# A change to a kernel

A Trainium2 kernel in raw Bass. Each change is traced through the code before it is run; then its result is given, and at the end why.

## The inputs

The reference program's inputs, by name, type and shape:

~~~text
x: float32 [4096, 64]
adj: int32 [4096, 4096]
L0_gnn_W: float32 [64, 64]
L0_gnn_a: float32 [128, 1]
L1_gnn_weight_w: float32 [64, 64]
L1_gnn_weight_a: float32 [128, 1]
L1_gnn_bias: float32 [64]
L2_gnn_W: float32 [64, 64]
L2_gnn_a: float32 [128, 1]
L3_gnn_W: float32 [64, 64]
L3_gnn_a: float32 [128, 1]
~~~

## The kernel

This version passes the check below. Parts that the changes do not touch are left out, as marked.

~~~python
from contextlib import ExitStack
import numpy as np
import concourse.bass as bass
from concourse import mybir
ALU = mybir.AluOpType
ACT = mybir.ActivationFunctionType
AX = mybir.AxisListType.X
F32 = mybir.dt.float32
F16 = mybir.dt.float16
BF16 = mybir.dt.bfloat16
I32 = mybir.dt.int32
P = 128
N = 4096
F = 64
TILES = N // P
LAYERS = 4
ALPHA = [0.2, 0.01, 0.2, 0.01]
ELU = [True, False, True, True]
BIAS_LAYER = 1
EPS = 1e-5
MASKED = -1e30
FLOOR = -1e20
BITS = 16
WORDS = N // BITS
WORDS_C = P // BITS
TCOL = F
SCOL = F + 1
WX = F + 2
UNIT = 64
UNITS = [24, 11, 9, 8, 7, 7, 6, 6] + [5] * 4 + [4] * 12 + [3] * 8
ROOM = [96] + [16] * 19 + [8] * 12
_UBASE = [sum(UNITS[:k]) for k in range(TILES + 1)]
OFFSET = [_UBASE[k] * UNIT % P for k in range(TILES)]
FIRST = [_UBASE[k] * UNIT // P for k in range(TILES + 1)]
CHUNKS = [-(-(OFFSET[k] + UNITS[k] * UNIT) // P) for k in range(TILES)]
PLACE = [sum(CHUNKS[:k]) for k in range(TILES + 1)]
NCH = FIRST[TILES]
assert _UBASE[TILES] * UNIT % P == 0
MAXC = max(CHUNKS)
MAXR = max(ROOM)
TILES_OF_CHUNK = [[k for k in range(TILES) if FIRST[k] <= c < FIRST[k] + CHUNKS[k]] for c in range(NCH)]
OWN = [sum(1 for t in TILES_OF_CHUNK if t[0] == k) for k in range(TILES)]
CENTER = N // 2
BATCHES = [(0, 1), (1, 3)] + [(k, 4) for k in range(4, TILES - 4, 4)] + [(TILES - 4, 2), (TILES - 2, 2)]
BMAX = 4
PART = 16
PART_ROOM = 24
LANES = max(ROOM) // PART
for _k, _n in BATCHES:
    assert len(set(ROOM[_k:_k + _n])) == 1 and OFFSET[_k] == 0
MAXB = max(n * ROOM[k] for k, n in BATCHES)
MAXBC = max(sum(CHUNKS[k:k + n]) for k, n in BATCHES)
CODE_BANKS = 3
GATHER_START = 3
GATHER_SHARE = 4
GROUP = 4
GROUPS = TILES // GROUP
SEG = 4
SEGS = []
for _k in range(TILES):
    for _c in range(0, CHUNKS[_k], SEG):
        SEGS.append((_k, _c, min(SEG, CHUNKS[_k] - _c)))
NSEG = len(SEGS)
SEG0 = [min(q for q in range(NSEG) if SEGS[q][0] == k) for k in range(TILES)]
SEGN = [sum(1 for s in SEGS if s[0] == k) for k in range(TILES)]
GROUP_END = [SEG0[g * GROUP + GROUP - 1] + SEGN[g * GROUP + GROUP - 1] for g in range(GROUPS)]
RING = 12
TRING = 8
LAG = {"spread": 0, "slope": 1, "mask": 2, "exp": 2, "turn": 3, "copy_turned": 4, "aggregate": 4,
       "combine": 5, "elu": 6, "center": 7, "rstd": 8, "scale": 10, "turn_x": 11, "copy_x": 12,
       "project": 14, "copy_wh": 15, "own": 15}
ROUNDS = TILES + max(LAG.values())
def tile_of(stage, i):
    k = i - LAG[stage]
    return k if 0 <= k < TILES else None
def segs(k):
    return () if k is None else range(SEG0[k], SEG0[k] + SEGN[k])
def group_of(stage, i):
    k = i - LAG[stage]
    return k // GROUP if 0 <= k < TILES and k % GROUP == GROUP - 1 else None
CONST_WIDTHS = [P, P, P, WORDS_C + 1, NCH, MAXR, BITS, TILES, 2 * TILES]
def pieces(b):
    k0, n = BATCHES[b]
    per = 512 // (ROOM[k0] + 1)
    total = FIRST[k0 + n] - FIRST[k0]
    return [(c, min(per, total - c)) for c in range(0, total, per)]
PIECE0 = [sum(len(pieces(j)) for j in range(b)) for b in range(len(BATCHES) + 1)]
def gat_kernel(nc, x_in, adj, adj_t, weights, bias, consts, out):
    with ExitStack() as ctx:
        def sb(name, shape, dt):
            return ctx.enter_context(nc.sbuf_tensor(name, shape, dt))
        def bank(name):
            return ctx.enter_context(nc.psum_tensor(name, [P, 512], F32))
        def sem(name):
            return ctx.enter_context(nc.semaphore(name))
        table = [nc.dram_tensor(f"table{l}", [N, WX], F32, kind="Internal").ap() for l in range(LAYERS)]
        packed = sb("packed", [P, sum(CONST_WIDTHS)], F32)
        ident, ones, before_f, packer_f, slot_col, room_row, bit_next, half_less, limits_row = [
            packed[:, sum(CONST_WIDTHS[:i]):sum(CONST_WIDTHS[:i + 1])] for i in range(len(CONST_WIDTHS))]
        limits = limits_row.rearrange("p (a k) -> p a k", a=2)
        before = sb("before", [P, P], BF16)
# ... lines 102 to 112 left out
        bias_sb = sb("bias_sb", [P, F], F32)
        x = sb("x", [P, TILES, F], F32)
        wh = sb("wh", [P, TILES, WX], F32)
        xt = sb("xt", [F, 2, GROUP * P], F32)
# ... lines 117 to 142 left out
        lonely = sb("lonely", [P, TILES], F32)
# ... lines 144 to 152 left out
        seg_sum = sb("seg_sum", [P, NSEG], F32)
        sloped_own = sb("sloped_own", [P, TILES], F32)
        row_max = sb("row_max", [P, TILES], F32)
        neg_max = sb("neg_max", [P, TILES], F32)
        den = sb("den", [P, GROUP], F32)
        num, res, low, elow = [key[:, i // 2, 2 * (i % 2):2 * (i % 2) + 2, :].rearrange(
            "p a (j f) -> p a j f", j=GROUP) for i in range(4)]
        lone_rows = arena[:, 3, 0:TILES * F].bitcast(F32).rearrange("p (k f) -> p k f", k=TILES)
        stats = sb("stats", [P, GROUP, 6], F32)
        mean_var = sb("mean_var", [P, 2, GROUP, 2], F32)
        stat = sb("stat", [P, 2, GROUP], F32)
        var = sb("var", [P, 2, GROUP], F32)
        rstd = sb("rstd", [P, 2, GROUP], F32)
# ... lines 166 to 172 left out
        agg_ps = banks[4:6]
        xt_ps = wh_ps = banks[7]
# ... lines 175 to 206 left out
        x_made = sem("x_made")
# ... lines 208 to 210 left out
        wh_copied = sem("wh_copied")
        written = sem("written")
# ... lines 213 to 216 left out
        slope_made = sem("slope_made")
# ... lines 218 to 223 left out
        aggregated = sem("aggregated")
        agg_read = sem("agg_read")
        den_made = sem("den_made")
        res_made = sem("res_made")
        low_made = sem("low_made")
        elow_made = sem("elow_made")
        var_made = sem("var_made")
        ln_made = sem("ln_made")
        rstd_made = sem("rstd_made")
        stored = sem("stored")
# ... lines 234 to 252 left out
        NLOAD = 4
        block = ctx.enter_context(nc.Block())
        tab_v = [t.rearrange("(p k) f -> p k f", p=P) for t in table]
        def tcol_wide(ap):
            return ap.broadcast_to([P, P])
        @block.sync
        def _(sp):
            sp.dma_start(wx[:, :, :], weights).then_inc(loaded, 16)
            sp.dma_start(packed[:, :], consts["packed"]).then_inc(loaded, 16)
            sp.dma_start(fix_f[:, :], consts["fix"]).then_inc(loaded, 16)
            sp.dma_start(bit_mask[:, :], consts["bit_mask"]).then_inc(loaded, 16)
            for k in range(TILES):
                if k >= 3:
                    sp.wait_ge(mask_made, k - 2)
                sp.dma_start(arena[:, k % 3, :], adj_t[k]).then_inc(adj_loaded[k % 3], 16)
                if k == 0:
                    sp.dma_start(x[:, :, :], x_in).then_inc(x_loaded, 16)
                    sp.dma_start(slot_row[:, :], consts["slot_row"]).then_inc(slots_loaded, 16)
                    sp.dma_start(bias_sb[:, :], bias.rearrange("(o f) -> o f", o=1).broadcast_to([P, F])).then_inc(
                        slots_loaded, 16)
            sp.wait_ge(flag_made, 1)
            over_flag = sp.value_load(flag[0:1, 0:1], min_val=0, max_val=1)
            with sp.If(over_flag == 0):
                for l in range(LAYERS):
                    for g in range(GROUPS):
                        if l < LAYERS - 1:
                            n = (l + 1) * GROUPS + g
                            sp.wait_ge(wh_copied, n + 1)
                            sp.dma_start(tab_v[l + 1][:, g * GROUP:(g + 1) * GROUP, :],
                                         wh[:, g * GROUP:(g + 1) * GROUP, :]).then_inc(written, 16)
                        else:
                            sp.wait_ge(x_made, l * GROUPS + g + 1)
                            sp.dma_start(out[:, g * GROUP:(g + 1) * GROUP, :],
                                         x[:, g * GROUP:(g + 1) * GROUP, :]).then_inc(stored, 16)
                sp.wait_ge(stored, 16 * GROUPS)
                sp.wait_ge(written, 16 * (1 + (LAYERS - 1) * GROUPS))
            with sp.Else():
                for l in range(LAYERS):
                    with sp.Fori(0, TILES) as k:
                        sp.wait_ge(d_x, l * TILES + k + 1)
                        sp.dma_start(arena[:, 0, :], adj[bass.ts(k, P), :]).then_inc(d_adj, 16)
                sp.wait_ge(d_x, LAYERS * TILES + 1)
                sp.dma_start(out, x[:, :, :]).then_inc(stored, 16)
                sp.wait_ge(stored, 16)
                sp.wait_ge(written, 16)
        @block.gpsimd
        def _(pool):
            def slot_rows(b):
                k0, n = BATCHES[b]
                if b >= 1:
                    pool.wait_ge(penalty_made, b)
                    pool.wait_ge(list_made, PIECE0[b])
                for k in range(k0, k0 + n):
                    at, w = (PLACE[k] - PLACE[k0]) * P, CHUNKS[k] * P
                    pool.wait_ge(signed, k + 1)
                    nc.gpsimd.tensor_tensor(inrow[:, at:at + w], begun[:, at:at + w], ended[:, at:at + w],
                                            ALU.subtract).then_inc(slots_made, 1)
            def columns(b):
                k0, n = BATCHES[b]
                places = n * ROOM[k0]
                wide = [P, places, BITS]
                pool.wait_ge(word_made, b + 1)
                nc.gpsimd.tensor_copy(word_f[:, 0:places], word[:, 0:places]).then_inc(word_turned, 1)
                pool.wait_ge(word_turned, b + 1)
                if b >= 1:
                    pool.wait_ge(col_used, b)
                nc.gpsimd.tensor_tensor(colv[:, 0:places * BITS].rearrange("p (r b) -> p r b", b=BITS),
                                        word_f[:, 0:places].unsqueeze(2).broadcast_to(wide),
                                        bit_next[:, :].unsqueeze(1).broadcast_to(wide), ALU.add).then_inc(col_made, 1)
            def gather(l, k, c):
                pool.indirect_dma_start(
                    out=xg[:, c, :], out_offset=None, in_=table[l][:, :],
                    in_offset=bass.IndirectOffsetOnAxis(ap=index[:, c:c + 1], axis=0),
                ).then_inc(gathered[k], 16)
            def gather_some(count, made):
                for c in range(started[0], min(started[0] + count, FIRST[BATCHES[made][0]] if made < len(BATCHES) else NCH)):
                    k = TILES_OF_CHUNK[c][0]
                    b = [b for b, (k0, n) in enumerate(BATCHES) if k0 <= k < k0 + n][0]
                    if started[0] == 0 or c == FIRST[BATCHES[b][0]]:
                        pool.wait_ge(index_made, b + 1)
                    gather(0, k, c)
                    started[0] += 1
            started = [0]
            pool.wait_ge(loaded, 16 * NLOAD)
            for b in range(len(BATCHES)):
                if b == GATHER_START:
                    pool.wait_ge(written, 16)
                if b >= 1:
                    slot_rows(b - 1)
# ... lines 342 to 346 left out
            gather_some(NCH, len(BATCHES))
            pool.wait_ge(flag_made, 1)
            over_flag = pool.value_load(flag[0:1, 0:1], min_val=0, max_val=1)
            with pool.If(over_flag == 0):
                for l in range(1, LAYERS):
                    pool.wait_ge(written, 16 * (1 + l * GROUPS))
                    for k in range(TILES):
                        if k % GROUP == 0:
                            pool.wait_ge(aggregated, (l - 1) * NSEG + GROUP_END[k // GROUP])
                        for c in range(FIRST[k] + CHUNKS[k] - OWN[k], FIRST[k] + CHUNKS[k]):
                            gather(l, k, c)
            with pool.Else():
                for k in range(TILES):
                    pool.wait_ge(gathered[k], 16 * OWN[k])
        @block.tensor
        def _(pe):
            def turn_rows(n, g, bank_free):
                if n >= 1:
                    pe.wait_ge(bank_free, n)
                for j in range(GROUP):
                    t = nc.tensor.transpose(xt_ps[0:F, j * P:(j + 1) * P], x[:, g * GROUP + j, :], ident[:, :])
                t.then_inc(xt_made, 1)
            def project_rows(n, l, dst=wh_ps):
                pe.wait_ge(xt_copied, n + 1)
                if n >= 1:
                    pe.wait_ge(wh_copied, n)
                for j in range(GROUP):
                    t = nc.tensor.matmul(dst[:, j * WX:(j + 1) * WX], xt[:, n % 2, j * P:(j + 1) * P],
                                         wx[:, l, :], start=True, stop=True)
                t.then_inc(wh_made, 1)
            def sum_rows(l):
                pe.wait_ge(xt_copied, (l + 1) * GROUPS)
                pe.wait_ge(wh_copied, (l + 1) * GROUPS)
                for g in range(GROUPS):
                    t = nc.tensor.matmul(wh_ps[:, 0:F], xsum[:, g:g + 1].broadcast_to([F, P]), wx[:, l, 0:F],
                                         start=(g == 0), stop=(g == GROUPS - 1))
                t.then_inc(sum_made, 1)
            pe.wait_ge(loaded, 16 * NLOAD)
            for l in range(LAYERS):
                if l >= 1:
                    pe.wait_ge(wx_copied, l)
                nc.tensor.transpose(xt_ps[0:F, 0:F], wx[:, l, 0:F], ident[0:F, 0:F]).then_inc(wt_done, 1)
                pe.wait_ge(wt_copied, l + 1)
                nc.tensor.matmul(wh_ps[0:F, 0:2], wt[:, :], wx[:, l, F:WX], start=True, stop=True).then_inc(wa_done, 1)
            pe.wait_ge(wx_copied, LAYERS)
            pe.wait_ge(cast_made, 1)
            def pack(k):
                pe.wait_ge(mask_made, k + 1)
                if k >= CODE_BANKS:
                    pe.wait_ge(codes_read, k - CODE_BANKS + 1)
                codes = codes_ps[k % CODE_BANKS]
                w = WORDS_C + 1
                nc.tensor.matmul(codes[:, 0:TILES * w], ones_b[0:3, :], fix[:, :], start=True, stop=False)
                for c in range(TILES):
                    t = nc.tensor.matmul(codes[:, c * w:(c + 1) * w], masks[:, k % 2, c * P:(c + 1) * P],
                                         packer[:, :], start=False, stop=(c == TILES - 1))
                t.then_inc(codes_made, 1)
            def first_slots(b):
                pe.wait_ge(deg_made, b + 1)
                nc.tensor.matmul(off_ps[:, 0:BATCHES[b][1]], before[:, :], degb[:, 0:BATCHES[b][1]],
                                 start=True, stop=True).then_inc(off_made, 1)
# ... lines 408 to 444 left out
            with pe.If(over_flag == 0):
                def spread(l, q):
# ... lines 447 to 450 left out
                    if n >= len(score_ps):
                        pe.wait_ge(masked, n - len(score_ps) + 1)
                    c1 = FIRST[k] + c0
                    at = (PLACE[k] + c0) * P
# ... lines 455 to 461 left out
                def turn(l, q):
                    k, c0, m = SEGS[q]
                    n = l * NSEG + q
                    pe.wait_ge(exped, n + 1)
                    if n >= 2:
                        pe.wait_ge(turned_copied, n - 1)
                    for c in range(m):
                        t = nc.tensor.transpose(turned_ps[n % 2][:, c * P:(c + 1) * P],
                                                score[:, n % RING, c * P:(c + 1) * P], ident[:, :])
                    t.then_inc(turned, 1)
                def aggregate(l, q):
                    k, c0, m = SEGS[q]
                    n = l * NSEG + q
                    ng = l * GROUPS + k // GROUP
                    if k % GROUP == 0 and c0 == 0 and ng >= 2:
                        pe.wait_ge(agg_read, ng - 1)
                    pe.wait_ge(turned_copied, n + 1)
                    for c in range(m):
                        t = nc.tensor.matmul(agg_ps[ng % 2][:, (k % GROUP) * F:(k % GROUP + 1) * F],
                                             slots_t[:, n % TRING, c * P:(c + 1) * P],
                                             xg[:, FIRST[k] + c0 + c, 0:F],
                                             start=(c0 + c == 0), stop=(c0 + c == CHUNKS[k] - 1))
                    t.then_inc(aggregated, 1)
                for l in range(LAYERS):
                    if l >= 1:
                        sum_rows(l)
                    for i in range(ROUNDS):
# ... lines 489 to 496 left out
                        if g is not None and l < LAYERS - 1:
                            pe.wait_ge(x_made, l * GROUPS + g + 1)
                            if g == 0:
                                pe.wait_ge(sum_copied, l + 1)
# ... lines 501 to 503 left out
            with pe.Else():
                for l in range(LAYERS):
                    if l > 0:
                        pe.wait_ge(d_x, l * TILES + 1)
                        for g in range(GROUPS):
                            turn_rows(l * GROUPS + g, g, wh_copied)
                            project_rows(l * GROUPS + g, l)
                    pe.wait_ge(wh_copied, (l + 1) * GROUPS)
                    for k in range(TILES):
                        n = l * TILES + k
                        if n >= 2:
                            pe.wait_ge(d_trow_copied, n - 1)
                        nc.tensor.transpose(banks[2 + n % 2][:, 0:P], tcol_wide(wh[:, k, TCOL:TCOL + 1]),
                                            ident[:, :]).then_inc(d_trow, 1)
                    with pe.Fori(0, TILES) as k:
                        pe.wait_ge(d_exp, l * TILES + k + 1)
# ... lines 520 to 530 left out
                            if c4 == TILES // 4 - 1:
                                t.then_inc(d_agg, 1)
        @block.scalar
        def _(sc):
            def copy_wh(n, g, src=wh_ps):
                sc.wait_ge(wh_made, n + 1)
                nc.scalar.copy(wh[:, g * GROUP:(g + 1) * GROUP, :],
                               src[:, 0:GROUP * WX].rearrange("p (j f) -> p j f", j=GROUP)).then_inc(wh_copied, 1)
            def copy_xt(n):
                sc.wait_ge(xt_made, n + 1)
                if n >= 2:
                    sc.wait_ge(wh_made, n - 1)
                nc.scalar.activation(xt[:, n % 2, :], xt_ps[0:F, :], ACT.Copy,
                                     accum_out=xsum[:, n % GROUPS:n % GROUPS + 1]).then_inc(xt_copied, 1)
            def estimate_rstd(h, n, scale, asked, logged, answered, count):
                sc.wait_ge(asked, count)
                nc.scalar.activation(rstd[:, h, 0:n], var[:, h, 0:n], ACT.Ln, scale=scale).then_inc(logged, 1)
                sc.wait_ge(logged, count)
                nc.scalar.activation(rstd[:, h, 0:n], rstd[:, h, 0:n], ACT.Exp, scale=-0.5).then_inc(answered, 1)
            nc.scalar.preload_act_table_set("natural_log_exp_and_others")
            for l in range(LAYERS):
                sc.wait_ge(wt_done, l + 1)
                if l >= 1:
                    sc.wait_ge(wa_done, l)
                nc.scalar.copy(wt[:, :], xt_ps[0:F, 0:F]).then_inc(wt_copied, 1)
            def make_mask(k):
                sc.wait_ge(adj_loaded[k % 3], 16 * (k // 3 + 1))
                if k >= 2:
                    sc.wait_ge(codes_made, k - 1)
                nc.scalar.activation(masks[:, k % 2, :], arena[:, k % 3, :], ACT.Sign, bias=half[:, :]).then_inc(mask_made, 1)
# ... lines 561 to 573 left out
            for b in range(len(BATCHES) + 1):
                if b < len(BATCHES):
                    k0, n = BATCHES[b]
                    for k in range(k0, k0 + n):
# ... lines 578 to 582 left out
                        if k == GROUPS + 1:
                            sc.wait_ge(wh_copied, GROUPS)
                            sc.dma_start(tab_v[0], wh[:, :, :]).then_inc(written, 16)
                if b >= 1:
                    slot_signs(b - 1)
            sc.wait_ge(flag_made, 1)
            over_flag = sc.value_load(flag[0:1, 0:1], min_val=0, max_val=1)
            with sc.If(over_flag == 0):
                def slope(l, q):
                    k, c0, m = SEGS[q]
                    n = l * NSEG + q
                    sc.wait_ge(score_made, n + 1)
                    if n >= RING:
                        sc.wait_ge(turned, n - RING + 1)
                    if k % GROUP == 0 and c0 == 0:
                        sc.wait_ge(slope_made, l * GROUPS + k // GROUP + 1)
                    nc.scalar.activation(score[:, n % RING, 0:m * P], score_ps[n % len(score_ps)][:, 0:m * P], ACT.Relu,
                                         bias=sloped_own[:, k:k + 1], scale=ALPHA[l] - 1.0).then_inc(sloped, 1)
                def exponentials(l, q):
                    k, c0, m = SEGS[q]
                    n = l * NSEG + q
                    sc.wait_ge(max_made, l * TILES + k + 1)
                    s = score[:, n % RING, 0:m * P]
                    nc.scalar.activation(s, s, ACT.Exp, bias=neg_max[:, k:k + 1],
                                         accum_out=seg_sum[:, q:q + 1]).then_inc(exped, 1)
                def copy_turned(l, q):
                    k, c0, m = SEGS[q]
                    n = l * NSEG + q
                    sc.wait_ge(turned, n + 1)
                    if n >= TRING:
                        sc.wait_ge(aggregated, n - TRING + 1)
                    nc.scalar.copy(slots_t[:, n % TRING, 0:m * P], turned_ps[n % 2][:, 0:m * P]).then_inc(turned_copied, 1)
                def elu_part(l, g):
                    sc.wait_ge(agg_read, l * GROUPS + g + 1)
                    nc.scalar.activation(elow[:, g % 2, :, :], num[:, g % 2, :, :], ACT.Exp).then_inc(elow_made, 1)
                for l in range(LAYERS):
                    for i in range(ROUNDS):
                        for q in segs(tile_of("copy_turned", i)):
                            copy_turned(l, q)
                        g = group_of("copy_wh", i)
                        if g is not None and l < LAYERS - 1:
                            copy_wh((l + 1) * GROUPS + g, g)
                        g = group_of("copy_x", i)
                        if g is not None and l < LAYERS - 1:
                            copy_xt((l + 1) * GROUPS + g)
                        for q in segs(tile_of("slope", i)):
                            slope(l, q)
                        g = group_of("rstd", i)
                        if g is not None:
                            estimate_rstd(g % 2, GROUP, -2.0, var_made, ln_made, rstd_made, l * GROUPS + g + 1)
                        g = group_of("elu", i)
                        if g is not None and ELU[l]:
                            elu_part(l, g)
                        for q in segs(tile_of("exp", i)):
                            exponentials(l, q)
            with sc.Else():
                e = 0
                for l in range(LAYERS):
# ... lines 641 to 651 left out
                    with sc.Fori(0, TILES) as k:
                        sc.wait_ge(d_x, l * TILES + k + 1)
                        nc.scalar.activation(z, arena[:, 3, :].bitcast(F32), ACT.Identity,
                                             bias=sloped_own[:, bass.ds(k, 1)], scale=ALPHA[l]).then_inc(d_z, 1)
                        sc.wait_ge(d_max, l * TILES + k + 1)
                        nc.scalar.activation(z, arena[:, 1, :].bitcast(F32), ACT.Exp, bias=neg_max[:, 0:1],
                                             accum_out=seg_sum[:, 0:1]).then_inc(d_exp, 1)
                        for c4 in range(TILES // 4):
                            sc.wait_ge(d_turned, (l * TILES + k) * (TILES // 4) + c4 + 1)
                            nc.scalar.copy(dense_t[:, :], turned_ps[0][:, :]).then_inc(d_turned_copied, 1)
                        sc.wait_ge(d_low, l * TILES + k + 1)
                        nc.scalar.activation(elow[:, 0, 0, :], low[:, 0, 0, :], ACT.Exp).then_inc(d_elow, 1)
                        estimate_rstd(0, 1, 1.0, d_var, d_ln, d_rstd, l * TILES + k + 1)
        @block.vector
        def _(v):
            steps = [0]
            def link(ins):
                steps[0] += 1
                ins.then_inc(dve, 1)
                v.wait_ge(dve, steps[0])
            def copy_wh(n, g):
                v.wait_ge(wh_made, n + 1)
                nc.vector.tensor_copy(wh[:, g * GROUP:(g + 1) * GROUP, :],
                                      wh_ps[:, 0:GROUP * WX].rearrange("p (j f) -> p j f", j=GROUP)).then_inc(wh_copied, 1)
            nc.vector.memset(half[:, :], -0.5)
            v.wait_ge(loaded, 16 * NLOAD)
            for dst, src in [(packer, packer_f), (fix, fix_f), (ones_b, ones), (before, before_f), (ident_b, ident)]:
                t = nc.vector.tensor_copy(dst[:, :], src[:, :])
            t.then_inc(cast_made, 1)
            for l in range(LAYERS):
                v.wait_ge(wa_done, l + 1)
                nc.vector.tensor_copy(wx[:, l, TCOL:TCOL + 1], wh_ps[0:F, 1:2])
                nc.vector.tensor_copy(wx[:, l, SCOL:SCOL + 1], wh_ps[0:F, 0:1]).then_inc(wx_copied, 1)
            lane = [(dve, 0)] * max(BMAX, LANES)
            counts = {}
            def ready(j=None):
                for at in set(lane if j is None else [lane[j]]):
                    if at[1] > 0:
                        v.wait_ge(*at)
            def done(ins, j=None, signal=None):
                signal = signal or dve
                if signal is dve:
                    steps[0] += 1
                    count = steps[0]
                else:
                    count = counts[signal] = counts.get(signal, 0) + 1
                ins.then_inc(signal, 1)
                for t in range(len(lane)) if j is None else [j]:
                    lane[t] = (signal, count)
            def first_round(k, j, room):
                v.wait_ge(codes_made, k + 1)
                both = codes_ps[k % CODE_BANKS][:, 0:TILES * (WORDS_C + 1)].rearrange("p (c w) -> p c w", w=WORDS_C + 1)
                words = both[:, :, 0:WORDS_C]
                found = top[:, j * room:j * room + 8]
                done(nc.vector.max(out=found, in_=words), j)
                done(nc.vector.tensor_reduce(deg[:, k:k + 1], both[:, :, WORDS_C], AX, ALU.add), j,
                     codes_read if room == 8 else None)
                if room > 8:
                    ready(j)
                    done(nc.vector.match_replace(out=key[:, 0, j, :].rearrange("p (c w) -> p c w", w=WORDS_C),
                                                 in_to_replace=found, in_values=words, imm_value=0.0), j, codes_read)
# ... lines 713 to 808 left out
            nc.vector.tensor_reduce(over_sum[:, :], over[:, :, :].rearrange("p a b -> p (a b)"), AX,
                                    ALU.add).then_inc(over_made, 1)
            v.wait_ge(over_summed, 1)
            nc.vector.tensor_scalar(flag[0:1, 0:1], off_ps[0:1, 0:1], 0.0, None, ALU.is_gt).then_inc(flag_made, 1)
            v.wait_ge(flag_made, 1)
            over_flag = v.value_load(flag[0:1, 0:1], min_val=0, max_val=1)
            def center(link, h, n, asked):
                wide = [P, n, F]
                y, st, sq = res[:, h, 0:n, :], stat[:, h, 0:n], num[:, h, 0:n, :]
                link(nc.vector.tensor_reduce(st, y, AX, ALU.add))
                link(nc.vector.tensor_scalar(st, st, -1.0 / F, None, ALU.mult))
                link(nc.vector.tensor_tensor(y, y, st.unsqueeze(2).broadcast_to(wide), ALU.add))
                link(nc.vector.tensor_tensor(sq, y, y, ALU.mult))
                link(nc.vector.tensor_reduce(st, sq, AX, ALU.add))
                nc.vector.tensor_scalar(var[:, h, 0:n], st, 1.0 / F, EPS, ALU.mult, ALU.add).then_inc(asked, 1)
            def scale_rows(link, h, n, xs, answered, count, last):
                y, st, r, va = res[:, h, 0:n, :], stat[:, h, 0:n], rstd[:, h, 0:n], var[:, h, 0:n]
                v.wait_ge(answered, count)
                link(nc.vector.tensor_tensor(st, r, r, ALU.mult))
                link(nc.vector.tensor_tensor(st, st, va, ALU.mult))
                link(nc.vector.tensor_scalar(st, st, -0.5, 1.5, ALU.mult, ALU.add))
                link(nc.vector.tensor_tensor(st, st, r, ALU.mult))
                last(nc.vector.tensor_tensor(xs, y, st.unsqueeze(2).broadcast_to([P, n, F]), ALU.mult))
            with v.If(over_flag == 0):
                def slope(l, g):
                    k = g * GROUP
                    nc.vector.tensor_scalar(sloped_own[:, k:k + GROUP], wh[:, k:k + GROUP, SCOL], ALPHA[l] - 1.0, None,
                                            ALU.mult).then_inc(slope_made, 1)
                def mask_scores(l, k):
                    for q in segs(k):
                        _, c0, m = SEGS[q]
                        n = l * NSEG + q
                        y = score[:, n % RING, 0:m * P]
                        v.wait_ge(sloped, n + 1)
                        nc.vector.tensor_tensor_reduce(out=y, in0=score_ps[n % len(score_ps)][:, 0:m * P], in1=y, scale=1.0,
                                                       scalar=MASKED, op0=ALU.add, op1=ALU.max,
                                                       accum_out=seg_max[:, q:q + 1]).then_inc(masked, 1)
                    q = SEG0[k]
                    v.wait_ge(masked, l * NSEG + q + SEGN[k])
                    rm = seg_max[:, q:q + 1]
                    if SEGN[k] > 1:
                        rm = row_max[:, k:k + 1]
                        link(nc.vector.tensor_reduce(rm, seg_max[:, q:q + SEGN[k]], AX, ALU.max))
                    nc.vector.tensor_scalar(neg_max[:, k:k + 1], rm, FLOOR, -1.0, ALU.max, ALU.mult).then_inc(max_made, 1)
                def combine(l, g):
                    k0, h = g * GROUP, g % 2
                    y = num[:, h, :, :]
                    v.wait_ge(aggregated, l * NSEG + GROUP_END[g])
                    several = max(SEGN[k0:k0 + GROUP]) > 1
                    if several:
                        for j in range(GROUP):
                            q, n = SEG0[k0 + j], SEGN[k0 + j]
                            t = nc.vector.tensor_reduce(den[:, j:j + 1], seg_sum[:, q:q + n], AX, ALU.add)
                        link(t)
                    src = den[:, :] if several else seg_sum[:, SEG0[k0]:SEG0[k0] + GROUP]
                    link(nc.vector.tensor_tensor(den[:, :], src, lonely[:, k0:k0 + GROUP], ALU.add))
                    link(nc.vector.reciprocal(den[:, :], den[:, :]))
                    for j in range(GROUP):
                        t = nc.vector.scalar_tensor_tensor(
                            out=y[:, j, :], in0=agg_ps[(l * GROUPS + g) % 2][:, j * F:(j + 1) * F],
                            scalar=den[:, j:j + 1], in1=lone_rows[:, k0 + j, :], op0=ALU.mult, op1=ALU.add)
                    t.then_inc(agg_read, 1)
                    v.wait_ge(agg_read, l * GROUPS + g + 1)
                    xs = x[:, k0:k0 + GROUP, :]
                    if l == BIAS_LAYER:
                        link(nc.vector.tensor_tensor(y, y, bias_sb[:, :].unsqueeze(1).broadcast_to([P, GROUP, F]), ALU.add))
                    if ELU[l]:
                        nc.vector.scalar_tensor_tensor(out=res[:, h, :, :], in0=y, scalar=0.0, in1=xs,
                                                       op0=ALU.max, op1=ALU.add).then_inc(res_made, 1)
                    else:
                        nc.vector.tensor_tensor(res[:, h, :, :], y, xs, ALU.add).then_inc(res_made, 1)
                def norm_stats(l, g):
                    h = g % 2
                    y = res[:, h, :, :]
                    v.wait_ge(res_made, l * GROUPS + g + 1)
                    if ELU[l]:
                        v.wait_ge(elow_made, sum(ELU[:l]) * GROUPS + g + 1)
                        link(nc.vector.scalar_tensor_tensor(out=y, in0=elow[:, h, :, :], scalar=1.0, in1=y,
                                                            op0=ALU.min, op1=ALU.add))
                    for j in range(GROUP):
                        t = nc.vector.bn_stats(out=stats[:, j, :], in_=y[:, j, :])
                    link(t)
                    for j in range(GROUP):
                        t = nc.vector.bn_aggr(out=mean_var[:, h, j, :], in_=stats[:, j, :])
                    link(t)
                    nc.vector.tensor_scalar(var[:, h, :], mean_var[:, h, :, 1], -0.5, -0.5 * EPS, ALU.mult,
                                            ALU.add).then_inc(var_made, 1)
                    nc.vector.tensor_tensor(y, y, mean_var[:, h, :, 0].unsqueeze(2).broadcast_to([P, GROUP, F]),
                                            ALU.subtract).then_inc(centered, 1)
                def norm_rows(l, g):
                    h = g % 2
                    st, r = stat[:, h, :], rstd[:, h, :]
                    v.wait_ge(rstd_made, l * GROUPS + g + 1)
                    link(nc.vector.tensor_tensor(st, r, r, ALU.mult))
                    link(nc.vector.tensor_tensor(st, st, var[:, h, :], ALU.mult))
                    link(nc.vector.scalar_tensor_tensor(out=st, in0=st, scalar=1.5, in1=r, op0=ALU.add, op1=ALU.mult))
                    v.wait_ge(centered, l * GROUPS + g + 1)
                    nc.vector.tensor_tensor(x[:, g * GROUP:(g + 1) * GROUP, :], res[:, h, :, :],
                                            st.unsqueeze(2).broadcast_to([P, GROUP, F]), ALU.mult).then_inc(x_made, 1)
                for l in range(LAYERS):
                    for i in range(ROUNDS):
                        if l == 0 and i == 0:
                            v.wait_ge(wh_copied, GROUPS)
                            for g in range(GROUPS):
                                slope(0, g)
                        if i == 0:
                            v.wait_ge(sum_made, l + 1)
                            nc.vector.tensor_scalar(sum_wh[:, :], wh_ps[:, 0:F], 1.0 / N, None,
                                                    ALU.mult).then_inc(sum_copied, 1)
                            v.wait_ge(sum_copied, l + 1)
                            link(nc.vector.tensor_tensor(lone_rows[:, :, :],
# ... lines 920 to 934 left out
                        if g is not None and l < LAYERS - 1:
                            v.wait_ge(wh_copied, (l + 1) * GROUPS + g + 1)
                            slope(l + 1, g)
            with v.Else():
                nc.vector.memset(stat[:, 0, 0:1], 0.0).then_inc(d_x, 1)
                v.wait_ge(d_x, 1)
                for l in range(LAYERS):
# ... lines 942 to 952 left out
                        def dlink(ins):
                            n[0] += 1
                            ins.then_inc(d_dve, 1)
                            v.wait_ge(d_dve, (l * TILES + k) * per + n[0])
# ... lines 957 to 980 left out
                        def last(ins):
                            ins.then_inc(d_x, 1)
                            v.wait_ge(d_x, l * TILES + k + 2)
# ... lines 984 to 998 left out
    def rows(a):
        return np.broadcast_to(np.asarray(a), (P, len(a)))
# ... lines 1001 to 1009 left out
def kernel(x, adj, L0_gnn_W, L0_gnn_a, L1_gnn_weight_w, L1_gnn_weight_a, L1_gnn_bias,
# ... lines 1011 to 1025 left out
    for name, a in feeds.items():
        a = _np.ascontiguousarray(a)
        arrays[f"in_{name}"] = a
        aps[name] = nc.dram_tensor(f"in_{name}", a.shape, _mybir.dt.from_np(a.dtype), kind="ExternalInput").ap()
    out = nc.dram_tensor("out_x", (P, TILES, F), _mybir.dt.float32, kind="ExternalOutput").ap()
# ... lines 1031 to 1035 left out
~~~

## The check

Each version is built for the chip and then run in the instruction-level simulator with its race detector on. The run must end, and the outputs must be finite and agree with the reference within bounds. A version can fail by a data race, a semaphore race, a deadlock, NaN or inf, wrong values, a read of memory that it has not written, or a refusal by the build. The simulator fills memory that was never written with NaN and refuses most reads of bytes that still belong to an earlier tile.

## Change 1, to the kernel above

~~~diff
--- before.py
+++ after.py
@@ -54,7 +54,9 @@
 GATHER_START = 3
 GATHER_SHARE = 4
 GROUP = 4
-GROUPS = TILES // GROUP
+START = list(range(0, TILES - GROUP + 1, GROUP)) + [TILES - 2, TILES]
+GROUPS = len(START) - 1
+GROUP_OF = [max(g for g in range(GROUPS) if START[g] <= k) for k in range(TILES)]
 SEG = 4
 SEGS = []
 for _k in range(TILES):
@@ -63,21 +65,24 @@
 NSEG = len(SEGS)
 SEG0 = [min(q for q in range(NSEG) if SEGS[q][0] == k) for k in range(TILES)]
 SEGN = [sum(1 for s in SEGS if s[0] == k) for k in range(TILES)]
-GROUP_END = [SEG0[g * GROUP + GROUP - 1] + SEGN[g * GROUP + GROUP - 1] for g in range(GROUPS)]
+GROUP_END = [SEG0[START[g + 1] - 1] + SEGN[START[g + 1] - 1] for g in range(GROUPS)]
 RING = 12
 TRING = 8
 LAG = {"spread": 0, "slope": 1, "mask": 2, "exp": 2, "turn": 3, "copy_turned": 4, "aggregate": 4,
        "combine": 5, "elu": 6, "center": 7, "rstd": 8, "scale": 10, "turn_x": 11, "copy_x": 12,
        "project": 14, "copy_wh": 15, "own": 15}
-ROUNDS = TILES + max(LAG.values())
+SHORT = START[-2] - START[-3]
+ROUNDS = TILES + max(LAG.values()) + GROUP - SHORT
 def tile_of(stage, i):
     k = i - LAG[stage]
     return k if 0 <= k < TILES else None
 def segs(k):
     return () if k is None else range(SEG0[k], SEG0[k] + SEGN[k])
 def group_of(stage, i):
-    k = i - LAG[stage]
-    return k // GROUP if 0 <= k < TILES and k % GROUP == GROUP - 1 else None
+    for g in range(GROUPS):
+        if i == START[g + 1] - 1 + LAG[stage] + (GROUP - SHORT if g == GROUPS - 1 else 0):
+            return g
+    return None
 CONST_WIDTHS = [P, P, P, WORDS_C + 1, NCH, MAXR, BITS, TILES, 2 * TILES]
 def pieces(b):
     k0, n = BATCHES[b]
@@ -278,12 +283,12 @@
                         if l < LAYERS - 1:
                             n = (l + 1) * GROUPS + g
                             sp.wait_ge(wh_copied, n + 1)
-                            sp.dma_start(tab_v[l + 1][:, g * GROUP:(g + 1) * GROUP, :],
-                                         wh[:, g * GROUP:(g + 1) * GROUP, :]).then_inc(written, 16)
+                            sp.dma_start(tab_v[l + 1][:, START[g]:START[g + 1], :],
+                                         wh[:, START[g]:START[g + 1], :]).then_inc(written, 16)
                         else:
                             sp.wait_ge(x_made, l * GROUPS + g + 1)
-                            sp.dma_start(out[:, g * GROUP:(g + 1) * GROUP, :],
-                                         x[:, g * GROUP:(g + 1) * GROUP, :]).then_inc(stored, 16)
+                            sp.dma_start(out[:, START[g]:START[g + 1], :],
+                                         x[:, START[g]:START[g + 1], :]).then_inc(stored, 16)
                 sp.wait_ge(stored, 16 * GROUPS)
                 sp.wait_ge(written, 16 * (1 + (LAYERS - 1) * GROUPS))
             with sp.Else():
@@ -351,8 +356,8 @@
                 for l in range(1, LAYERS):
                     pool.wait_ge(written, 16 * (1 + l * GROUPS))
                     for k in range(TILES):
-                        if k % GROUP == 0:
-                            pool.wait_ge(aggregated, (l - 1) * NSEG + GROUP_END[k // GROUP])
+                        if k in START:
+                            pool.wait_ge(aggregated, (l - 1) * NSEG + GROUP_END[GROUP_OF[k]])
                         for c in range(FIRST[k] + CHUNKS[k] - OWN[k], FIRST[k] + CHUNKS[k]):
                             gather(l, k, c)
             with pool.Else():
@@ -363,14 +368,15 @@
             def turn_rows(n, g, bank_free):
                 if n >= 1:
                     pe.wait_ge(bank_free, n)
-                for j in range(GROUP):
-                    t = nc.tensor.transpose(xt_ps[0:F, j * P:(j + 1) * P], x[:, g * GROUP + j, :], ident[:, :])
+                for j in range(START[g + 1] - START[g]):
+                    t = nc.tensor.transpose(xt_ps[0:F, j * P:(j + 1) * P], x[:, START[g] + j, :], ident[:, :])
                 t.then_inc(xt_made, 1)
             def project_rows(n, l, dst=wh_ps):
                 pe.wait_ge(xt_copied, n + 1)
                 if n >= 1:
                     pe.wait_ge(wh_copied, n)
-                for j in range(GROUP):
+                g = n % GROUPS
+                for j in range(START[g + 1] - START[g]):
                     t = nc.tensor.matmul(dst[:, j * WX:(j + 1) * WX], xt[:, n % 2, j * P:(j + 1) * P],
                                          wx[:, l, :], start=True, stop=True)
                 t.then_inc(wh_made, 1)
@@ -472,12 +478,13 @@
                 def aggregate(l, q):
                     k, c0, m = SEGS[q]
                     n = l * NSEG + q
-                    ng = l * GROUPS + k // GROUP
-                    if k % GROUP == 0 and c0 == 0 and ng >= 2:
+                    ng = l * GROUPS + GROUP_OF[k]
+                    j = k - START[GROUP_OF[k]]
+                    if k in START and c0 == 0 and ng >= 2:
                         pe.wait_ge(agg_read, ng - 1)
                     pe.wait_ge(turned_copied, n + 1)
                     for c in range(m):
-                        t = nc.tensor.matmul(agg_ps[ng % 2][:, (k % GROUP) * F:(k % GROUP + 1) * F],
+                        t = nc.tensor.matmul(agg_ps[ng % 2][:, j * F:(j + 1) * F],
                                              slots_t[:, n % TRING, c * P:(c + 1) * P],
                                              xg[:, FIRST[k] + c0 + c, 0:F],
                                              start=(c0 + c == 0), stop=(c0 + c == CHUNKS[k] - 1))
@@ -534,13 +541,14 @@
         def _(sc):
             def copy_wh(n, g, src=wh_ps):
                 sc.wait_ge(wh_made, n + 1)
-                nc.scalar.copy(wh[:, g * GROUP:(g + 1) * GROUP, :],
-                               src[:, 0:GROUP * WX].rearrange("p (j f) -> p j f", j=GROUP)).then_inc(wh_copied, 1)
+                nc.scalar.copy(wh[:, START[g]:START[g + 1], :],
+                               src[:, 0:(START[g + 1] - START[g]) * WX].rearrange("p (j f) -> p j f", f=WX)).then_inc(wh_copied, 1)
             def copy_xt(n):
                 sc.wait_ge(xt_made, n + 1)
                 if n >= 2:
                     sc.wait_ge(wh_made, n - 1)
-                nc.scalar.activation(xt[:, n % 2, :], xt_ps[0:F, :], ACT.Copy,
+                w = (START[n % GROUPS + 1] - START[n % GROUPS]) * P
+                nc.scalar.activation(xt[:, n % 2, 0:w], xt_ps[0:F, 0:w], ACT.Copy,
                                      accum_out=xsum[:, n % GROUPS:n % GROUPS + 1]).then_inc(xt_copied, 1)
             def estimate_rstd(h, n, scale, asked, logged, answered, count):
                 sc.wait_ge(asked, count)
@@ -594,8 +602,8 @@
                     sc.wait_ge(score_made, n + 1)
                     if n >= RING:
                         sc.wait_ge(turned, n - RING + 1)
-                    if k % GROUP == 0 and c0 == 0:
-                        sc.wait_ge(slope_made, l * GROUPS + k // GROUP + 1)
+                    if k in START and c0 == 0:
+                        sc.wait_ge(slope_made, l * GROUPS + GROUP_OF[k] + 1)
                     nc.scalar.activation(score[:, n % RING, 0:m * P], score_ps[n % len(score_ps)][:, 0:m * P], ACT.Relu,
                                          bias=sloped_own[:, k:k + 1], scale=ALPHA[l] - 1.0).then_inc(sloped, 1)
                 def exponentials(l, q):
@@ -614,7 +622,8 @@
                     nc.scalar.copy(slots_t[:, n % TRING, 0:m * P], turned_ps[n % 2][:, 0:m * P]).then_inc(turned_copied, 1)
                 def elu_part(l, g):
                     sc.wait_ge(agg_read, l * GROUPS + g + 1)
-                    nc.scalar.activation(elow[:, g % 2, :, :], num[:, g % 2, :, :], ACT.Exp).then_inc(elow_made, 1)
+                    nc.scalar.activation(elow[:, g % 2, 0:START[g + 1] - START[g], :],
+                                         num[:, g % 2, 0:START[g + 1] - START[g], :], ACT.Exp).then_inc(elow_made, 1)
                 for l in range(LAYERS):
                     for i in range(ROUNDS):
                         for q in segs(tile_of("copy_turned", i)):
@@ -629,7 +638,7 @@
                             slope(l, q)
                         g = group_of("rstd", i)
                         if g is not None:
-                            estimate_rstd(g % 2, GROUP, -2.0, var_made, ln_made, rstd_made, l * GROUPS + g + 1)
+                            estimate_rstd(g % 2, START[g + 1] - START[g], -2.0, var_made, ln_made, rstd_made, l * GROUPS + g + 1)
                         g = group_of("elu", i)
                         if g is not None and ELU[l]:
                             elu_part(l, g)
@@ -671,8 +680,8 @@
                 v.wait_ge(dve, steps[0])
             def copy_wh(n, g):
                 v.wait_ge(wh_made, n + 1)
-                nc.vector.tensor_copy(wh[:, g * GROUP:(g + 1) * GROUP, :],
-                                      wh_ps[:, 0:GROUP * WX].rearrange("p (j f) -> p j f", j=GROUP)).then_inc(wh_copied, 1)
+                nc.vector.tensor_copy(wh[:, START[g]:START[g + 1], :],
+                                      wh_ps[:, 0:(START[g + 1] - START[g]) * WX].rearrange("p (j f) -> p j f", f=WX)).then_inc(wh_copied, 1)
             nc.vector.memset(half[:, :], -0.5)
             v.wait_ge(loaded, 16 * NLOAD)
             for dst, src in [(packer, packer_f), (fix, fix_f), (ones_b, ones), (before, before_f), (ident_b, ident)]:
@@ -831,8 +840,8 @@
                 last(nc.vector.tensor_tensor(xs, y, st.unsqueeze(2).broadcast_to([P, n, F]), ALU.mult))
             with v.If(over_flag == 0):
                 def slope(l, g):
-                    k = g * GROUP
-                    nc.vector.tensor_scalar(sloped_own[:, k:k + GROUP], wh[:, k:k + GROUP, SCOL], ALPHA[l] - 1.0, None,
+                    k, k1 = START[g:g + 2]
+                    nc.vector.tensor_scalar(sloped_own[:, k:k1], wh[:, k:k1, SCOL], ALPHA[l] - 1.0, None,
                                             ALU.mult).then_inc(slope_made, 1)
                 def mask_scores(l, k):
                     for q in segs(k):
@@ -851,60 +860,64 @@
                         link(nc.vector.tensor_reduce(rm, seg_max[:, q:q + SEGN[k]], AX, ALU.max))
                     nc.vector.tensor_scalar(neg_max[:, k:k + 1], rm, FLOOR, -1.0, ALU.max, ALU.mult).then_inc(max_made, 1)
                 def combine(l, g):
-                    k0, h = g * GROUP, g % 2
-                    y = num[:, h, :, :]
+                    k0, k1, h = START[g], START[g + 1], g % 2
+                    m = k1 - k0
+                    y, rs = num[:, h, 0:m, :], res[:, h, 0:m, :]
                     v.wait_ge(aggregated, l * NSEG + GROUP_END[g])
-                    several = max(SEGN[k0:k0 + GROUP]) > 1
+                    several = max(SEGN[k0:k1]) > 1
                     if several:
-                        for j in range(GROUP):
+                        for j in range(m):
                             q, n = SEG0[k0 + j], SEGN[k0 + j]
                             t = nc.vector.tensor_reduce(den[:, j:j + 1], seg_sum[:, q:q + n], AX, ALU.add)
                         link(t)
-                    src = den[:, :] if several else seg_sum[:, SEG0[k0]:SEG0[k0] + GROUP]
-                    link(nc.vector.tensor_tensor(den[:, :], src, lonely[:, k0:k0 + GROUP], ALU.add))
-                    link(nc.vector.reciprocal(den[:, :], den[:, :]))
-                    for j in range(GROUP):
+                    dn = den[:, 0:m]
+                    src = dn if several else seg_sum[:, SEG0[k0]:SEG0[k0] + m]
+                    link(nc.vector.tensor_tensor(dn, src, lonely[:, k0:k1], ALU.add))
+                    link(nc.vector.reciprocal(dn, dn))
+                    for j in range(m):
                         t = nc.vector.scalar_tensor_tensor(
                             out=y[:, j, :], in0=agg_ps[(l * GROUPS + g) % 2][:, j * F:(j + 1) * F],
                             scalar=den[:, j:j + 1], in1=lone_rows[:, k0 + j, :], op0=ALU.mult, op1=ALU.add)
                     t.then_inc(agg_read, 1)
                     v.wait_ge(agg_read, l * GROUPS + g + 1)
-                    xs = x[:, k0:k0 + GROUP, :]
+                    xs = x[:, k0:k1, :]
                     if l == BIAS_LAYER:
-                        link(nc.vector.tensor_tensor(y, y, bias_sb[:, :].unsqueeze(1).broadcast_to([P, GROUP, F]), ALU.add))
+                        link(nc.vector.tensor_tensor(y, y, bias_sb[:, :].unsqueeze(1).broadcast_to([P, m, F]), ALU.add))
                     if ELU[l]:
-                        nc.vector.scalar_tensor_tensor(out=res[:, h, :, :], in0=y, scalar=0.0, in1=xs,
+                        nc.vector.scalar_tensor_tensor(out=rs, in0=y, scalar=0.0, in1=xs,
                                                        op0=ALU.max, op1=ALU.add).then_inc(res_made, 1)
                     else:
-                        nc.vector.tensor_tensor(res[:, h, :, :], y, xs, ALU.add).then_inc(res_made, 1)
+                        nc.vector.tensor_tensor(rs, y, xs, ALU.add).then_inc(res_made, 1)
                 def norm_stats(l, g):
                     h = g % 2
-                    y = res[:, h, :, :]
+                    m = START[g + 1] - START[g]
+                    y = res[:, h, 0:m, :]
                     v.wait_ge(res_made, l * GROUPS + g + 1)
                     if ELU[l]:
                         v.wait_ge(elow_made, sum(ELU[:l]) * GROUPS + g + 1)
-                        link(nc.vector.scalar_tensor_tensor(out=y, in0=elow[:, h, :, :], scalar=1.0, in1=y,
+                        link(nc.vector.scalar_tensor_tensor(out=y, in0=elow[:, h, 0:m, :], scalar=1.0, in1=y,
                                                             op0=ALU.min, op1=ALU.add))
-                    for j in range(GROUP):
+                    for j in range(m):
                         t = nc.vector.bn_stats(out=stats[:, j, :], in_=y[:, j, :])
                     link(t)
-                    for j in range(GROUP):
+                    for j in range(m):
                         t = nc.vector.bn_aggr(out=mean_var[:, h, j, :], in_=stats[:, j, :])
                     link(t)
-                    nc.vector.tensor_scalar(var[:, h, :], mean_var[:, h, :, 1], -0.5, -0.5 * EPS, ALU.mult,
+                    nc.vector.tensor_scalar(var[:, h, 0:m], mean_var[:, h, 0:m, 1], -0.5, -0.5 * EPS, ALU.mult,
                                             ALU.add).then_inc(var_made, 1)
-                    nc.vector.tensor_tensor(y, y, mean_var[:, h, :, 0].unsqueeze(2).broadcast_to([P, GROUP, F]),
+                    nc.vector.tensor_tensor(y, y, mean_var[:, h, 0:m, 0].unsqueeze(2).broadcast_to([P, m, F]),
                                             ALU.subtract).then_inc(centered, 1)
                 def norm_rows(l, g):
                     h = g % 2
-                    st, r = stat[:, h, :], rstd[:, h, :]
+                    m = START[g + 1] - START[g]
+                    st, r = stat[:, h, 0:m], rstd[:, h, 0:m]
                     v.wait_ge(rstd_made, l * GROUPS + g + 1)
                     link(nc.vector.tensor_tensor(st, r, r, ALU.mult))
-                    link(nc.vector.tensor_tensor(st, st, var[:, h, :], ALU.mult))
+                    link(nc.vector.tensor_tensor(st, st, var[:, h, 0:m], ALU.mult))
                     link(nc.vector.scalar_tensor_tensor(out=st, in0=st, scalar=1.5, in1=r, op0=ALU.add, op1=ALU.mult))
                     v.wait_ge(centered, l * GROUPS + g + 1)
-                    nc.vector.tensor_tensor(x[:, g * GROUP:(g + 1) * GROUP, :], res[:, h, :, :],
-                                            st.unsqueeze(2).broadcast_to([P, GROUP, F]), ALU.mult).then_inc(x_made, 1)
+                    nc.vector.tensor_tensor(x[:, START[g]:START[g + 1], :], res[:, h, 0:m, :],
+                                            st.unsqueeze(2).broadcast_to([P, m, F]), ALU.mult).then_inc(x_made, 1)
                 for l in range(LAYERS):
                     for i in range(ROUNDS):
                         if l == 0 and i == 0:
~~~

### Trace

1. Hunks in order:
- `START`, `GROUPS`, `GROUP_OF`: the group table.
- `GROUP_END`, `SHORT`, `ROUNDS`, `group_of`: the schedule of group stages.
- Sync: slices of `wh`, `x`, `tab_v` and `out`; counts on `wh_copied`, `x_made`, `written`, `stored`.
- Pool: the `aggregated` wait at `k in START`.
- PE: `turn_rows`, `project_rows` (bank 7, `xt`, `wx`) and `aggregate` (`agg_ps`, banks 4 and 5).
- Scalar: `copy_wh`, `copy_xt`, `slope`, `elu_part`, `estimate_rstd` widths.
- Vector: `copy_wh`, `slope`, `combine`, `norm_stats`, `norm_rows` widths on `num`, `res`, `den`, `var`, `stat`, `rstd`, `x`.

2. Table values. `range(0, 29, 4)` gives 0, 4, ..., 28, then 30 and 32 follow. `START` has ten entries, so `GROUPS` is 9. Groups 0 to 6 hold four tiles; group 7 holds 28 and 29; group 8 holds 30 and 31. `GROUP_OF[28]` is 7 and `GROUP_OF[31]` is 8. `SHORT = START[-2] - START[-3]` is 30 - 28 = 2. `ROUNDS` is 32 + 15 + 2 = 49. The last stage call is group 8 at lag 15: 31 + 15 + 2 = 48, inside `range(49)`. No group is dropped.

3. Group rounds, from `i == START[g + 1] - 1 + LAG[stage]`: group 0 at 3 + lag, group 3 at 15 + lag, group 5 at 23 + lag, group 6 at 27 + lag, group 7 at 29 + lag, group 8 at 33 + lag. The spacing is 4, except 2 between groups 6 and 7; between 7 and 8 it is 4 again because of the added 2.

4. Do the halves `h = g % 2` of `num`, `res`, `var` and `rstd` survive that spacing? Group 5 (h = 1) is scaled at 33 and group 7 combines at 34. Group 6 (h = 0) is scaled at 37 and group 8 combines at 38. Each reader comes ahead of the next writer there, with the `link`, `elow_made`, `rstd_made` and `var_made` waits between them. `elow` of group 8 is written after `agg_read` of group 8, which Vector signals after `norm_stats(6)`, whose `elow` read a `link` closed. Across layers, group 8 and the next group 0 both use h = 0: `norm_rows(l, 8)` is round 43 of layer l. Its `x_made` feeds the PE turn and projection, whose `wh_copied` Vector waits on before `slope(l + 1, 8)`. That closes the odd count.

5. Aggregation banks use `ng % 2` with `ng = l * 9 + group`, which alternates across layers too. Tile 30, ng = 8, waits `agg_read` >= 7, so group 6 has been read. It is issued at round 34, while `combine(0, 6)` is at round 32 and needs `GROUP_END[6]`, which tile 27 supplies at round 31. No cycle. Columns are `j * F` with j at most 3, at most 256 fp32 of the 512 in a bank.

6. Counts. Sync sends nine `written` increments per layer, and Pool waits 16 * (1 + 9l), the full sum. `slope_made` receives nine per layer; the Scalar wait at tile 30 in layer 0 is 9, and Vector supplies nine before its rounds. Pool waits at k = 30 for `GROUP_END[8]`, which is NSEG, so all aggregates of the previous layer come first.

7. Operand widths. `copy_wh` for two tiles reads 2 * 66 = 132 columns split by `f=WX`, giving j = 2 and matching `wh[:, 28:30, :]`. `copy_xt` reads 256 columns, exactly what two transposes wrote, so the accumulated sum takes in no stale column. `xsum` is indexed to 8; its allocation is among the left-out lines, so its width cannot be settled here.

8. Startup. Scalar stores `table0` at `k == GROUPS + 1`, now 10 instead of 9. Batch 3 covers tiles 8 to 11, so the store still falls in the batch in which Pool waits `written`. Parts of that startup loop are left out; nothing printed contradicts it.

9. Bank 7 next. `xt_ps = wh_ps = banks[7]`, so transposed rows and projected rows alternate in one bank. A group there must run turn, copy_x, project, copy_wh before the next group turns. Rounds for middle group 3 in layer 0: turn 15 + 11 = 26, copy_x 27, project 29, copy_wh 30. Group 4 turns at 19 + 11 = 30, after project 29 in PE order. Its bank wait is served by the Scalar copy in round 30.

10. Same for the ends. Group 6: turn 38, copy_x 39, project 41, copy_wh 42. Group 7: turn 29 + 11 = 40, copy_x 41, project 43, copy_wh 44. Group 7 turns on PE one round before group 6 is projected. Does a wait stop it? `turn_rows` has `pe.wait_ge(bank_free, n)`. For l = 0, g = 7, n is 9 + 7 = 16. The fast path's call is left out; the dense call passes `wh_copied`.

11. Can the hidden argument be something milder? Scalar's fast-path `copy_wh((l + 1) * GROUPS + g, g)` uses the default `src=wh_ps`, so the projection must land in bank 7. A turn into that bank therefore has to come after the preceding `wh_copied`. With an earlier signal such as `xt_copied`, the original spacing would let the group 4 transposes overwrite the bank while Scalar reads group 3's projection. The shared bank calls for `wh_copied`.

12. Following it: `wh_copied` >= 16 needs the copy with index 15, which is group 6 of the next layer. That copy starts with `sc.wait_ge(wh_made, 16)`. The sixteenth `wh_made` comes from `project_rows(15, ...)`, which PE issues at round 41. PE is blocked on its own queue at round 40, and matmuls run in program order, so the projection never issues. Scalar stops at round 42 in `copy_wh`. Sync waits for `wh_copied` 16 and Pool for `written`. The cycle is inside PE's order and does not depend on timing.

13. If the hidden signal were weaker, group 7's transposes and group 6's projection would cross in bank 7, a data race instead. The extra delay moves only group 8, where project 7 at 43 comes before turn 8 at 44, so that pair is fine. The failing pair is 6 and 7, in layer 0, the first layer with a following projection.

14. Weighing: widths, counts and halves close, while `xsum` and startup remain partly unseen. The PE wait at round 40 for a copy fed by its own round 41 is certain on every schedule under the argument the shared bank requires. The forecast is a deadlock, with a bank 7 race as the lesser alternative.

Verdict before the run: it deadlocks (chance of passing: 4 in 100).

### Result

The version deadlocked.

~~~text
DeadlockException: Deadlock detected!
simulate(): machine quiescent with 13 timeline(s) still parked — deadlock:
  Core 0: PE waits for ACT, ACT waits for PE.
  The program has branches, so an instruction said to be still to come may never run.
  Core 0: PE is stuck at I-3494 (Matmult, kernel.py:372): wh_copied (Sem138) is 15 and must be >= 16. ACT I-6820 (TensorCopy, kernel.py:544) would add 1, but comes 4 instructions after I-6813, where ACT is stuck; 47 more instructions would add to it.
  Core 0: ACT is stuck at I-6813 (EventSemaphore, just before kernel.py:551): xt_made (Sem135) is 16 and must be >= 17. PE I-3495 (Matmult, kernel.py:372) would add 1, but comes 1 instruction after I-3494, where PE is stuck; 46 more instructions would add to it.
  Core 0: SP is stuck at I-145 (DMACopy, kernel.py:286): wh_copied (Sem138) is 15 and must be >= 16. ACT I-6820 (TensorCopy, kernel.py:544)
~~~

## Trying a fix

Steps 10 and 12 found it: PE waits `wh_copied` 16 (at 15) in group 7's turn; ACT waits `xt_made` 17, four instructions ahead of the needed copy. The cut message's SP waits likewise. `group_of` must space bank 7 stages by four for groups 7 and 8.

~~~diff
--- before.py
+++ after.py
@@ -73,5 +73,5 @@
        "project": 14, "copy_wh": 15, "own": 15}
 SHORT = START[-2] - START[-3]
-ROUNDS = TILES + max(LAG.values()) + GROUP - SHORT
+ROUNDS = TILES + max(LAG.values()) + 2 * (GROUP - SHORT)
 def tile_of(stage, i):
     k = i - LAG[stage]
@@ -81,5 +81,6 @@
 def group_of(stage, i):
     for g in range(GROUPS):
-        if i == START[g + 1] - 1 + LAG[stage] + (GROUP - SHORT if g == GROUPS - 1 else 0):
+        late = 1 if LAG[stage] >= LAG["turn_x"] else 0
+        if i == START[g + 1] - 1 + LAG[stage] + (GROUP - SHORT) * max(0, g - GROUPS + 2 + late):
             return g
     return None
~~~

From `turn_x` on, groups 6, 7 and 8 are four rounds apart: projections at 41, 45 and 49, turns of 7 and 8 at 42 and 46. Each turn follows the preceding projection. The last copy is at 50, inside `range(51)`; earlier stages keep their rounds and half reuse. Left-out round code and a hidden later fault are the remaining risks, but the original spacing of four makes a pass probable. Chance of passing: 84 in 100.

The patched version passed the check.

The run confirms that PE and ACT get past group 7's turn and that nothing else fails the check; the patched version was not run on a chip. It cures the fault and adds no wait. From `turn_x` on, the stages of groups 7 and 8 come two rounds later than in change 1. "must space bank 7 stages by four" is too strong: the turn only has to follow the preceding projection on PE, and `copy_xt` the preceding `copy_wh` on ACT.

## Why change 1 failed

The deciding rule comes from the code: a turn that waits for the previous group's copy has to come after that group's projection on PE. Before the change all groups had four tiles, more than the three rounds between `turn_x` and `project`. A chip would hang too (not run): the Trainium skill's TensorE page has matmuls start in program order, and its page on hangs lists unsatisfiable semaphore waits as a cause.

The trace in hindsight. The forecast was right, and steps 10 and 12 reached the real cause, with the correct rounds 40 and 41 and the correct value 16.

Step 12 is false in "Scalar stops at round 42 in `copy_wh`". ACT stops at round 41 in `copy_xt(16)`, on `xt_made` 16 against 17.

Step 6 is false in "Sync sends nine `written` increments per layer". Layers 0 to 2 do so, each by 16; layer 3 signals `stored`.

Steps 10 and 11 rested on the left-out fast-path call and inferred `wh_copied`; the message confirms it. That removes the condition behind step 13's race. The patched version turns group 7 at round 42, after group 6's projection. Step 7's doubt about the width of `xsum` and step 8's about the startup rest on left-out lines; the patched version changes neither and passes.

To carry over. When uneven groups change a software pipeline's rounds, compare each group's turn round with the previous group's project round for every adjacent pair, since a turn that waits for that group's copy must not precede its projection on the same engine.
